# Context rows supplied already transposed by the host: the context load, its buffers and semaphores, the x transpose, and the Q/K/V projections that read them

A Trainium2 kernel in raw Bass, reviewed for correctness before it was run.

## The reference

~~~python
import numpy as np
import jax
import jax.numpy as jnp
def _softmax(x, axis=-1):
    return jax.nn.softmax(x, axis=axis)
def _gelu(x):
    return jax.nn.gelu(x, approximate=True)
def _silu(x):
    return jax.nn.silu(x)
def _sigmoid(x):
    return jax.nn.sigmoid(x)
def _layernorm(x, axis=-1, eps=1e-05):
    m = jnp.mean(x, axis=axis, keepdims=True)
    v = jnp.var(x, axis=axis, keepdims=True)
    return (x - m) / jnp.sqrt(v + eps)
def _scatter_add(tgt, idx, src, axis=0):
    return tgt.at[idx].add(src)
def _segment_sum(src, seg, n):
    return jax.ops.segment_sum(src, seg, n)
kernel_name = 'mk_xattn_ffn_d1_seqx_r4_355d5a'
def setup_inputs(seed: int=0):
    np.random.seed(seed)
    _w = jnp.asarray
    def _rec_inputs():
        import jax
        import jax.numpy as jnp
        _rk = jax.random.key(seed)
        x = -0.0002928 + 1 * jax.random.normal(jax.random.fold_in(_rk, 1), (32, 128, 256), jnp.float32)
        _lenS = 128 - jax.random.randint(jax.random.fold_in(_rk, 7), (32,), 0, max(1, 128 // 4) + 1, jnp.int32)
        _lenS2 = 128 - jax.random.randint(jax.random.fold_in(_rk, 8), (32,), 0, max(1, 128 // 4) + 1, jnp.int32)
        _ctx_1024P = jax.random.normal(jax.random.fold_in(_rk, 11), (32, 16, 256), jnp.float32)
        _ctx_1024c = jax.random.dirichlet(jax.random.fold_in(_rk, 511), 0.3 * jnp.ones((16,), jnp.float32), (32, 128))
        _ctx_1024t = jnp.einsum('bsk,bkd->bsd', _ctx_1024c, _ctx_1024P)
        _ctx_1024t = _ctx_1024t * jax.lax.rsqrt(jnp.mean(jnp.square(_ctx_1024t)) + 1e-12) * 0.953939
        ctx_1024 = -1.39393e-06 + 0.999914 * (_ctx_1024t + 0.3 * jax.random.normal(jax.random.fold_in(_rk, 611), (32, 128, 256), jnp.float32))
        return (x, ctx_1024)
    x, ctx_1024 = _rec_inputs()
    def _L0_xattn_setup():
        import jax, jax.numpy as jnp
        import numpy as np
        N_HEADS = 16
        D_MODEL = 256
        D_K = D_MODEL // N_HEADS
        B, T = (2, 512)
        key = jax.random.key(seed)
        ks = jax.random.split(key, 12)
        s = 1.0 / np.sqrt(D_MODEL)
        inp = {'q': jax.random.normal(ks[0], (B, T, D_MODEL), jnp.float32), 'k': jax.random.normal(ks[1], (B, T, D_MODEL), jnp.float32), 'v': jax.random.normal(ks[2], (B, T, D_MODEL), jnp.float32), 'Wq': jax.random.normal(ks[3], (D_MODEL, D_MODEL), jnp.float32) * s, 'bq': jax.random.normal(ks[4], (D_MODEL,), jnp.float32) * s, 'Wk': jax.random.normal(ks[5], (D_MODEL, D_MODEL), jnp.float32) * s, 'bk': jax.random.normal(ks[6], (D_MODEL,), jnp.float32) * s, 'Wv': jax.random.normal(ks[7], (D_MODEL, D_MODEL), jnp.float32) * s, 'bv': jax.random.normal(ks[8], (D_MODEL,), jnp.float32) * s, 'Wo': jax.random.normal(ks[9], (D_MODEL, D_MODEL), jnp.float32) * s, 'bo': jax.random.normal(ks[10], (D_MODEL,), jnp.float32) * s, 'alpha': jnp.ones((1, N_HEADS, 1, 1), jnp.float32) * 10.0}
        return inp
    _L0_xattn_all = _L0_xattn_setup()
    _L0_xattn_in = {k: v for k, v in _L0_xattn_all.items() if k in ('Wq', 'bq', 'Wk', 'bk', 'Wv', 'bv', 'Wo', 'bo', 'alpha')}
    del _L0_xattn_all
    def _L0_ffn_setup():
        import jax, jax.numpy as jnp
        import numpy as np
        B, T, D, H, E, K = (2, 1024, 256, 1024, 8, 2)
        key = jax.random.key(seed)
        ks = jax.random.split(key, 5)
        scale = 0.02
        x = jax.random.normal(ks[0], (B, T, D), dtype=jnp.float32)
        Wr = jax.random.normal(ks[1], (D, E), dtype=jnp.float32) * scale
        W1 = jax.random.normal(ks[2], (E, D, H), dtype=jnp.float32) * scale
        b1 = jnp.zeros((E, H), dtype=jnp.float32)
        W2 = jax.random.normal(ks[3], (E, H, D), dtype=jnp.float32) * scale
        b2 = jnp.zeros((E, D), dtype=jnp.float32)
        return {'x': x, 'Wr': Wr, 'W1': W1, 'b1': b1, 'W2': W2, 'b2': b2}
    _L0_ffn_all = _L0_ffn_setup()
    _L0_ffn_in = {k: v for k, v in _L0_ffn_all.items() if k in ('Wr', 'W1', 'b1', 'W2', 'b2')}
    del _L0_ffn_all
    return {'x': x, 'ctx_1024': ctx_1024, 'L0_xattn_Wq': _L0_xattn_in['Wq'], 'L0_xattn_bq': _L0_xattn_in['bq'], 'L0_xattn_Wk': _L0_xattn_in['Wk'], 'L0_xattn_bk': _L0_xattn_in['bk'], 'L0_xattn_Wv': _L0_xattn_in['Wv'], 'L0_xattn_bv': _L0_xattn_in['bv'], 'L0_xattn_Wo': _L0_xattn_in['Wo'], 'L0_xattn_bo': _L0_xattn_in['bo'], 'L0_xattn_alpha': _L0_xattn_in['alpha'], 'L0_ffn_Wr': _L0_ffn_in['Wr'], 'L0_ffn_W1': _L0_ffn_in['W1'], 'L0_ffn_b1': _L0_ffn_in['b1'], 'L0_ffn_W2': _L0_ffn_in['W2'], 'L0_ffn_b2': _L0_ffn_in['b2']}
def reference(x, ctx_1024, L0_xattn_Wq, L0_xattn_bq, L0_xattn_Wk, L0_xattn_bk, L0_xattn_Wv, L0_xattn_bv, L0_xattn_Wo, L0_xattn_bo, L0_xattn_alpha, L0_ffn_Wr, L0_ffn_W1, L0_ffn_b1, L0_ffn_W2, L0_ffn_b2):
    import jax
    import jax.numpy as jnp
    def _L0_xattn_ref(q, k, v, Wq, bq, Wk, bk, Wv, bv, Wo, bo, alpha):
        import jax, jax.numpy as jnp
        import numpy as np
        N_HEADS = 16
        D_MODEL = 256
        D_K = D_MODEL // N_HEADS
        B, T = (2, 512)
        Bsz, Tlen, _ = q.shape
        def proj(x, W, b):
            y = x @ W + b
            return y.reshape(Bsz, Tlen, N_HEADS, D_K).transpose(0, 2, 1, 3)
        qh = proj(q, Wq, bq)
        kh = proj(k, Wk, bk)
        vh = proj(v, Wv, bv)
        scores = jnp.einsum('bhqd,bhkd->bhqk', qh, kh)
        norm_q = jnp.linalg.norm(qh, axis=-1)
        norm_k = jnp.linalg.norm(kh, axis=-1)
        D_udps = (norm_q[..., :, None] + norm_k[..., None, :]) ** 2
        D_safe = jnp.where(D_udps == 0.0, jnp.inf, D_udps)
        scores = alpha * 4.0 * scores / D_safe
        attn = jax.nn.softmax(scores, axis=-1)
        out = jnp.einsum('bhqk,bhkd->bhqd', attn, vh)
        out = out.transpose(0, 2, 1, 3).reshape(Bsz, Tlen, D_MODEL)
        return out @ Wo + bo
    def _L0_ffn_ref(x, Wr, W1, b1, W2, b2):
        import jax, jax.numpy as jnp
        import numpy as np
        B, T, D, H, E, K = (2, 1024, 256, 1024, 8, 2)
        logits = jnp.einsum('btd,de->bte', x, Wr)
        probs = jax.nn.softmax(logits, axis=-1)
        w, idx = jax.lax.top_k(probs, K)
        w = w / jnp.sum(w, axis=-1, keepdims=True)
        dispatch = jnp.sum(jax.nn.one_hot(idx, E, dtype=x.dtype) * w[..., None], axis=-2)
        h = jax.nn.gelu(jnp.einsum('btd,edh->ebth', x, W1) + b1[:, None, None, :], approximate=False)
        y = jnp.einsum('ebth,ehd->ebtd', h, W2) + b2[:, None, None, :]
        out = jnp.einsum('ebtd,bte->btd', y, dispatch)
        return out
    x = x + _L0_xattn_ref(_layernorm(x, axis=-1), ctx_1024, ctx_1024, L0_xattn_Wq, L0_xattn_bq, L0_xattn_Wk, L0_xattn_bk, L0_xattn_Wv, L0_xattn_bv, L0_xattn_Wo, L0_xattn_bo, L0_xattn_alpha)
    x = x + _L0_ffn_ref(_layernorm(x, axis=-1), L0_ffn_Wr, L0_ffn_W1, L0_ffn_b1, L0_ffn_W2, L0_ffn_b2)
    return x
_drawn_inputs = setup_inputs
def setup_inputs(seed=0):
    import zlib
    import numpy as np
    out = dict(_drawn_inputs(seed))
    spreads = {'L0_xattn_alpha': (10.0, 0.2), 'L0_ffn_b1': (0.0, 0.362), 'L0_ffn_b2': (0.0, 0.1)}
    factors = {'L0_xattn_bk': 3.395}
    for name, (base, spread) in spreads.items():
        noise = np.random.default_rng([zlib.crc32(name.encode()), seed]).standard_normal(out[name].shape)
        drawn = base * np.exp(spread * noise) if base else spread * noise
        out[name] = jnp.asarray(drawn.astype(out[name].dtype))
    for name, factor in factors.items():
        out[name] = (out[name] * factor).astype(out[name].dtype)
    return out
~~~

## The kernel before

This version passed the check below.

Parts that the change does not touch are left out, as marked.

~~~python
from contextlib import ExitStack
import numpy as np
import concourse.bass as bass
from concourse import mybir
F32, BF16, F16, I32 = mybir.dt.float32, mybir.dt.bfloat16, mybir.dt.float16, mybir.dt.int32
ALU, ACT, AX = mybir.AluOpType, mybir.ActivationFunctionType, mybir.AxisListType
P = 128
NB, D, NH, DK = 32, 256, 16, 16
NP = NB // 2
T = NB * P
DC = D // P
NE, H = 8, 1024
HC = H // P
EPS = 1e-5
TWO = 2
SLOT = TWO * P
NSLOT = 2 * T // SLOT + NE - 1
REGION = T + SLOT
REC = D + NE + 1
NSPLIT = 3
STRIP = 32
RROWS = NSPLIT * STRIP
VC = 32
X_SCALE = 2.0 ** 11
QK_SCALE = 2.0 ** 12
ONE = 1 << 23
LN2 = float(np.log(2.0))
CHAINS = {
# ... lines 29 to 46 left out
PLACE = {event: (chain, i, len(events)) for chain, events in CHAINS.items() for i, event in enumerate(events)}
TURNS = [
# ... lines 49 to 57 left out
def build(nc, ctx, io):
    (x, c, wq, bq, wk, bk, wv, bv, wo, bo, alpha, wr, w1, b1, w2, b2, out) = io
    sems = {}
    def sig(event):
        name = PLACE[event][0] if event in PLACE else event
        if name not in sems:
            sems[name] = ctx.enter_context(nc.semaphore(name))
# ... lines 65 to 70 left out
    turns = [(what, it + d, freed, (it + d) // 2 + 1 if what == "rank" else it + d + 1 if b is None else 2 * (it + d) + b + 1)
             for it in range(-1, NP + 3) for what, d, freed, b in TURNS
             if 0 <= it + d < NP and (what != "rank" or (it + d) % 2)]
    turns.append(("cnt", 0, "cnt", 1))
    place = {(what, p): i for i, (what, p, _, _) in enumerate(turns)}
    xrec_d = nc.dram_tensor("xrec", [NE * REGION + SLOT, REC], I32).ap()
    w2s_d = nc.dram_tensor("w2s", [NE, P, 2 * HC * D], F16).ap()
    def alloc(stack, name, shape, dt):
        return stack.enter_context(nc.sbuf_tensor(name, shape, dt))
    def bank(name, shape, dt):
        return ctx.enter_context(nc.psum_tensor(name, shape, dt))
# ... lines 82 to 113 left out
    gen = [bank(f"gen{i}", [P, 512], F32) for i in range(3)]
    def turn(what, p):
        return gen[place[what, p] % 3]
    def turn_free(what, p):
        i = place[what, p] - 3
        return at(turns[i][2], turns[i][3])
    def pe_turn(pe, what, p):
        if place[what, p] >= 3:
            pe.wait_ge(*turn_free(what, p))
        return turn(what, p)
    with ExitStack() as a:
        wq_sb = alloc(a, "wq_sb", [P, DC, D], F32)
        wk_sb = alloc(a, "wk_sb", [P, DC, D], F32)
        wv_sb = alloc(a, "wv_sb", [P, DC, D], F32)
        wo_sb = alloc(a, "wo_sb", [P, DC, D], F32)
        wr_sb = alloc(a, "wr_sb", [P, DC, NE], F32)
# ... lines 130 to 132 left out
        bv_sb = alloc(a, "bv_sb", [P, D], F32)
        bv_wide = alloc(a, "bv_wide", [P, DC, P], F32)
        bo_sb = alloc(a, "bo_sb", [P, D], F32)
        al = alloc(a, "al", [P, NH], F32)
        amax = alloc(a, "amax", [P, 1], F32)
        abig = alloc(a, "abig", [P, 1], I32)
        arec = alloc(a, "arec", [P, 1], I32)
        escale = alloc(a, "escale", [P, 1], F32)
        colscale = alloc(a, "colscale", [P, 2 * NH], F32)
        signs = alloc(a, "signs", [P, 2 * NH], F32)
        idf = alloc(a, "idf", [P, P], F32)
        idb = alloc(a, "idb", [P, P], BF16)
        lstrict = alloc(a, "lstrict", [P, P], BF16)
        rank8 = alloc(a, "rank8", [P, 4, NE], F32)
        padrec = alloc(a, "padrec", [P, REC], I32)
        zrow = alloc(a, "zrow", [P, D], F32)
        mhalf = alloc(a, "mhalf", [P, 1], F32)
        io8 = alloc(a, "io8", [P, 4, NE], I32)
        tok = alloc(a, "tok", [P, 1], I32)
        wl = alloc(a, "wl", [P, 2048], F32)
        wst = alloc(a, "wst", [P, 2, 2048], F16)
        wss = alloc(a, "wss", [P, 1], F32)
        wdg = alloc(a, "wdg", [P, P], F32)
        wkk = alloc(a, "wkk", [P, 1], I32)
        wsc = alloc(a, "wsc", [P, 1], I32)
        wcl = alloc(a, "wcl", [P, 1], F32)
        pair = lambda name, shape, dt: [alloc(a, f"{name}{b}", shape, dt) for b in range(2)]
        xin, cin, xn = pair("xin", [P, D], F32), pair("cin", [P, D], F32), pair("xn", [P, D], F32)
        xct = pair("xct", [P, 2 * DC, P], F32)
        norm_bufs = {name: [[alloc(a, f"{name}{b}_{k}", [P, w], F32) for k, w in (("st6", 6), ("mv", 2), ("var", 1), ("rstd", 1))]
                            for b in range(2)] for name in ("ln", "lm")}
        qk = alloc(a, "qk", [P, 2, 2 * NH, DK], F32)
        qk2 = alloc(a, "qk2", [P, 2, 2 * NH, DK], F32)
        qu = pair("qu", [P, NH, DK], F32)
        ku = pair("ku", [P, 2, 2, 4, 2, DK], F32)
        n2 = alloc(a, "n2", [P, 2, 2 * NH], F32)
        na = {k: alloc(a, f"na_{k}", [P, 2, 2 * NH], I32 if k in ("mant", "ex") else F32)
              for k in ("mant", "ex", "exf", "ln", "ah", "y", "y2", "n2y2", "rn", "coef", "r1", "r2")}
        ar = alloc(a, "ar", [P, 2, 2, RROWS], BF16)
        qt, kt = pair("qt", [P, 2, P], F32), pair("kt", [P, 2, 2, P], F32)
        aq = pair("aq", [RROWS + NSPLIT, P], BF16)
        kbr = pair("kbr", [RROWS, P], BF16)
        uk = pair("uk", [RROWS + NSPLIT, NH * P], BF16)
        vz = pair("vz", [P, 2, NH, VC], F32)
        th, tw = pair("th", [P, 1024], F32), pair("tw", [P, 2, 4, P], F32)
        tm = pair("tm", [P, 8], F32)
        mhl = pair("mhl", [P, 2, 8], BF16)
        negb = alloc(a, "negb", [P, P], BF16)
        pt = pair("pt", [P, 2, 512], F32)
        osb = alloc(a, "osb", [P, 512], F32)
        rz = alloc(a, "rz", [P, 4, 4], F32)
        on = alloc(a, "on", [P, D], F32)
        ot = alloc(a, "ot", [P, DC, P], F32)
        xres, xb = pair("xres", [P, D], F32), pair("xb", [P, D], F32)
        x1 = pair("x1", [P, D], F32)
        xn2 = pair("xn2", [P, D], F32)
        xn2t = alloc(a, "xn2t", [P, DC, P], F32)
        rec = pair("rec", [P, 4, REC], I32)
        r = {k: alloc(a, f"r_{k}", [P, 4, NE], F32)
             for k in ("l", "q", "eq", "v", "oh1", "oh2", "w1", "w2", "pos", "m1", "m2")}
        rs = {k: alloc(a, f"rs_{k}", [P, 4], F32)
              for k in ("l1", "l2", "d", "e", "vm", "sm", "v1", "v2", "pos1", "pos2")}
        hot = alloc(a, "hot", [P, 4, NE], BF16)
        acc2 = alloc(a, "acc2", [P, 4, NE], BF16)
        idx = alloc(a, "idx", [P, 2, 4], I32)
        b1r = alloc(a, "b1r", [NE * HC, P], F32)
        b1q = alloc(a, "b1q", [P, NE, HC], F32)
        b1ss = alloc(a, "b1ss", [P, NE], F32)
        def weight_tile(which, ex, part):
            if which == 1:
                return w1s[:, ex:ex + 1, part, :, :].rearrange("p o k h -> p (o k h)")
            return wst[:, part, :]
        def slot_bcast(t):
            return t[0:1, :].unsqueeze(1).to_broadcast([1, NSLOT, NE])
        def sync_program(sp):
            for dst, src in ((wq_sb, wq), (wk_sb, wk), (wv_sb, wv), (wo_sb, wo), (wr_sb, wr)):
                sp.dma_start(dst[:, :, :], src.rearrange("(k q) n -> q k n", q=P)).then_inc(sig("set_w"), 16)
            sp.dma_start(b1r[:, :], b1.rearrange("e (m q) -> (e m) q", q=P)).then_inc(sig("set_w"), 16)
            def load(b, p):
                row = (2 * p + b) * P
                if p:
                    sp.wait_ge(*at(f"xn{b}", p))
                sp.dma_start(xin[b][:, :], x[row:row + P, :]).then_inc(sig(f"ldx{b}"), 16)
                if p:
                    sp.wait_ge(*at(f"xct{b}", p))
                sp.dma_start(cin[b][:, :], c[row:row + P, :]).then_inc(sig(f"ldc{b}"), 16)
            def residual(b, p):
                if p:
                    sp.wait_ge(*at(f"xb{b}", p))
                row = (2 * p + b) * P
                sp.dma_start(xres[b][:, :], x[row:row + P, :]).then_inc(sig(f"ldr{b}"), 16)
            def load_weights(p):
                if p:
                    sp.wait_ge(*at("wlo", p))
                if p < NE:
                    src = w1[p:p + 1, :, :].rearrange("o (k q) h -> q (o k) h", q=P)
                else:
                    src = w2[p - NE:p - NE + 1, :, :].rearrange("o (k q) h -> q (o k) h", q=P)
                sp.dma_start(wl[:, :].rearrange("q (k h) -> q k h", k=DC if p < NE else HC), src).then_inc(sig("ldw"), 16)
            def store_x1(b, p):
                sp.wait_ge(*at(f"x1{b}", p + 1))
                row = (2 * p + b) * P
                sp.dma_start(out[row:row + P, :], x1[b][:, :]).then_inc(sig(f"stx{b}"), 16)
            def flat_rows(p):
                for b in range(2):
                    sp.wait_ge(*at(f"rowk{b}", p + 1))
                    if p:
                        sp.wait_ge(*at(f"su{2 * b + 1}", p))
                    for s in range(NSPLIT):
                        dst = uk[b][RROWS + s:RROWS + s + 1, :].rearrange("o (j k) -> o j k", k=P)
                        sp.dma_start(dst, kbr[b][s * STRIP:s * STRIP + NH, :]).then_inc(sig(f"flat{b}"), 16)
            def store_w2(p):
                sp.wait_ge(*at("wlo", p + 1))
                sp.dma_start(w2s_d[p - NE:p - NE + 1, :, :].rearrange("o q h -> q (o h)"),
                             wst[:, :, :].rearrange("q s h -> q (s h)")).then_inc(sig("stw"), 16)
            for it in range(-2, NP + 2):
# ... lines 249 to 265 left out
                if it == -2:
                    sp.wait_ge(*at("set_pool", 4))
                    for i in range(TWO):
                        row = NE * REGION + i * P
                        sp.dma_start(xrec_d[row:row + P, :], padrec[:, :]).then_inc(sig("set_pad"), 16)
                    sp.wait_ge(*at("set_dve", 1))
                    sp.dma_start(out[T:T + P, :], zrow[:, :]).then_inc(sig("set_pad"), 16)
            sp.wait_ge(*at("cnt_i", 1))
            for e in range(0, NE, 2):
                row = sp.value_load(cnt_i[0:1, e:e + 1], min_val=0, max_val=T)
                sp.dma_start(xrec_d[bass.ds(row + e * REGION, SLOT), :].rearrange("(i q) w -> q i w", q=P),
                             padrec[:, :].unsqueeze(1).to_broadcast([P, TWO, REC])).then_inc(sig("pad_sp"), 16)
            sp.wait_ge(*dma("pad_sp", NE // 2))
            for b in range(2):
                sp.wait_ge(*dma(f"stx{b}", NP))
            sp.wait_ge(*dma("stw", NE))
            sp.wait_ge(*dma("set_pad", TWO + 1))
        def tensor_program(pe):
            pe.wait_ge(*at("set_pool", 2))
            pe.wait_ge(*dma("set_w", 6))
            pe.transpose(gen[0][:, 0:NE * HC], b1r[:, :], idf[0:NE * HC, 0:NE * HC]).then_inc(sig("set_bt"), 1)
            pe.wait_ge(*dma("set_v", 5))
            for k in range(DC):
                ins = pe.transpose(gen[2][:, k * P:(k + 1) * P], bv_sb[:, k * P:(k + 1) * P], idf[:, :])
            ins.then_inc(sig("set_bvt"), 1)
            pe.wait_ge(*at("set_dve", 2))
            pe.wait_ge(*at("set_b", 2))
            pe.matmul(pv_ps[:, 0:NE], ones_f[:, :], b1ss[:, :], start=True, stop=True).then_inc(sig("set_bs"), 1)
            pe.wait_ge(*at("set_bv", 1))
            for k in range(DC):
                ins = pe.matmul(gen[1][:, 0:D], bv_wide[:, k, :], wo_sb[:, k, :], start=(k == 0), stop=(k == DC - 1))
            ins.then_inc(sig("set_bvo"), 1)
            pe.wait_ge(*dma("set_uk", 2 * NSPLIT - 1))
            pe.wait_ge(*at("set_b", 3))
            pe.wait_ge(*at("set_bo", 1))
            def norm(b, p):
                g = pe_turn(pe, f"xct{b}", p)
                pe.wait_ge(*at(f"xn{b}", p + 1))
                pe.wait_ge(*dma(f"ldc{b}", p + 1))
                for i, src in enumerate((xn[b], cin[b])):
                    for k in range(DC):
                        o = (DC * i + k) * P
                        ins = pe.transpose(g[:, o:o + P], src[:, k * P:(k + 1) * P], idf[:, :])
                ins.then_inc(sig(f"xct{b}"), 1)
            def project(b, p):
                pe.wait_ge(*at(f"xce{b}", p + 1))
                g = pe_turn(pe, f"qk{b}", p)
                pe.matmul(g[:, :], ones_b[0:RROWS, :], bqp[:, :], start=True, stop=False)
                for i, w in ((0, wq_sb), (1, wk_sb)):
                    for k in range(DC):
                        ins = pe.matmul(g[:, i * D:(i + 1) * D], xct[b][:, DC * i + k, :], w[:, k, :],
                                        start=False, stop=(i == 1 and k == DC - 1))
                ins.then_inc(sig(f"qk{b}"), 1)
                g = pe_turn(pe, f"v{b}", p)
                for k in range(DC):
                    ins = pe.matmul(g[:, 0:D], xct[b][:, DC + k, :], wv_sb[:, k, :], start=(k == 0), stop=(k == DC - 1))
                ins.then_inc(sig(f"v{b}"), 1)
            def rows(p):
                pe.wait_ge(*at("parts", p + 1))
                gb = pe_turn(pe, "rows_t", p)[:, :].bitcast(BF16)
                for b in range(2):
                    for i in range(2):
                        o = (2 * b + i) * P
                        ins = pe.transpose(gb[0:RROWS, o:o + P], ar[:, b, i, :], idb[:, :])
                ins.then_inc(sig("rows_t"), 1)
            def stack(b, p):
                pe.wait_ge(*at("unit", p + 1))
                g = pe_turn(pe, f"qte{b}", p)
                for k in range(2):
                    src = qu[b][:, 8 * k:8 * k + 8, :].rearrange("p h d -> p (h d)")
                    ins = pe.transpose(g[:, k * P:(k + 1) * P], src, idf[:, :])
                ins.then_inc(sig(f"stq{b}"), 1)
                g = pe_turn(pe, f"kte{b}", p)
                for k in range(2):
                    for odd in range(2):
                        o = (2 * k + odd) * P
                        src = ku[b][:, k, odd, :, :, :].rearrange("p g s d -> p (g s d)")
                        ins = pe.transpose(g[:, o:o + P], src, idf[:, :])
                ins.then_inc(sig(f"stk{b}"), 1)
            def factors(n, p):
                b, h = divmod(n, 2)
                pe.wait_ge(*at(f"rowq{b}", p + 1))
                pe.wait_ge(*dma(f"flat{b}", NSPLIT * (p + 1)))
# ... lines 349 to 367 left out
            def turned(n, i, p):
# ... lines 369 to 372 left out
                for j in range(4):
                    pe.matmul(g[:, j * P:(j + 1) * P], tw[h][:, i, j, :], idf[:, :], is_transpose=True,
                              start=(j == 0), stop=False)
                if i == 0:
                    pe.wait_ge(*at(f"ml{n}", p + 1))
                for j in range(4):
                    for part in range(2):
                        m = mhl[h][:, part, 4 * i + j:4 * i + j + 1].to_broadcast([P, P])
                        ins = pe.matmul(g[:, j * P:(j + 1) * P], m, negb[:, :], start=False, stop=(j == 3 and part == 1))
                ins.then_inc(sig(f"tt{n}" if i else f"ta{n}"), 1)
            def values(n, p):
                b, h = divmod(n, 2)
                pe.wait_ge(*at(f"ve{b}", p + 1))
                if h == 0 and 2 * p + b:
                    pe.wait_ge(*at("osb", 2 * p + b))
                for i in range(2):
# ... lines 389 to 395 left out
            def heads_back(b, p):
                g = pe_turn(pe, f"ob{b}", p)
                pe.wait_ge(*at("osb", 2 * p + b + 1))
                for q in range(4):
                    ins = pe.transpose(g[:, q * P:(q + 1) * P], osb[:, q * P:(q + 1) * P], idf[:, :])
                ins.then_inc(sig("ob"), 1)
            def turn_on(b, p):
                g = pe_turn(pe, f"oc{b}", p)
                pe.wait_ge(*at("on", 2 * p + b + 1))
                for k in range(DC):
                    ins = pe.transpose(g[:, k * P:(k + 1) * P], on[:, k * P:(k + 1) * P], idf[:, :])
                ins.then_inc(sig("oc"), 1)
            def project_out(b, p):
# ... lines 409 to 413 left out
            def turn_y(b, p):
                g = pe_turn(pe, f"xu{b}", p)
                pe.wait_ge(*at(f"y{b}", p + 1))
                for k in range(DC):
                    ins = pe.transpose(g[:, k * P:(k + 1) * P], xn2[b][:, k * P:(k + 1) * P], idf[:, :])
                ins.then_inc(sig(f"xu{b}"), 1)
            def logits(b, p):
# ... lines 421 to 425 left out
            def ranks(p):
                g = pe_turn(pe, "rank", p)
                pe.wait_ge(*at("racc", p // 2 + 1))
                pe.matmul(g[:, 0:4 * NE], lstrict[:, :], hot[:, :, :].rearrange("p b e -> p (b e)"), start=True, stop=False)
                pe.matmul(g[:, 0:4 * NE], ones_b[:, :], acc2[:, :, :].rearrange("p b e -> p (b e)"),
                          start=False, stop=True).then_inc(sig("rank"), 1)
            def weight_products(p):
                pe.wait_ge(*dma("ldw", p + 1))
# ... lines 434 to 443 left out
            for it in range(-1, NP + 3):
# ... lines 445 to 487 left out
                if 0 <= it + 1 < NP:
                    norm(0, it + 1)
                if 0 <= it - 3 < NP and it % 2 == 0:
                    ranks(it - 3)
                if 0 <= it < NP:
# ... lines 493 to 503 left out
                    values(2, it - 1)
                if 0 <= it < NP:
                    factors(1, it)
                if 0 <= it - 1 < NP:
                    heads_back(0, it - 1)
                    values(3, it - 1)
                if 0 <= it < NP:
                    stack(1, it)
                if 0 <= it - 1 < NP:
                    turn_on(0, it - 1)
                if 0 <= it + 1 < NP:
                    project(1, it + 1)
            g = pe_turn(pe, "cnt", 0)
            pe.wait_ge(*at("racc", NP // 2))
            pe.matmul(g[:, 0:NE], ones_b[:, :], acc_cnt[:, :], start=True, stop=True).then_inc(sig("cnt_ps"), 1)
        def scalar_program(act):
            for dst, src, n in ((bqk[:, 0:D], bq, RROWS), (bqk[:, D:2 * D], bk, RROWS), (bv_sb[:, :], bv, P),
                                (bo_sb[:, :], bo, P), (al[:, :], alpha, P)):
                act.dma_start(dst, src.partition_broadcast(n)).then_inc(sig("set_v"), 16)
            act.wait_ge(*at("set_pool", 2))
            for b in range(2):
                for i in range(b == 0, NSPLIT):
                    act.dma_start(uk[b][i * STRIP:(i + 1) * STRIP, :], uk[0][0:STRIP, :]).then_inc(sig("set_uk"), 16)
            act.wait_ge(*at("set_a", 6))
            def x_turned(b, p):
                act.wait_ge(*at(f"xct{b}", p + 1))
                if p:
                    act.wait_ge(*at(f"v{b}", p))
                act.activation(xct[b][:, :, :], turn(f"xct{b}", p)[:, :].rearrange("p (a t) -> p a t", t=P),
                               ACT.Copy).then_inc(sig(f"xce{b}"), 1)
            def v_out(b, p):
                act.wait_ge(*at(f"v{b}", p + 1))
                if p >= 2:
                    act.wait_ge(*at(f"pv{2 * b + 1}", p - 1))
                act.activation(vz[b][:, p % 2, :, 0:DK], turn(f"v{b}", p)[:, 0:D].rearrange("p (h d) -> p h d", d=DK),
                               ACT.Copy).then_inc(sig(f"ve{b}"), 1)
            def squares(b, p):
                act.wait_ge(*at(f"qk{b}", p + 1))
                if p:
                    act.wait_ge(*at(f"n2{b}", p))
                g = turn(f"qk{b}", p)[:, :].rearrange("p (h d) -> p h d", d=DK)
                act.activation(qk2[:, b, :, :], g, ACT.Square).then_inc(sig(f"sq{b}"), 1)
                if p:
                    act.wait_ge(*at("unit", p))
                act.activation(qk[:, b, :, :], g, ACT.Copy).then_inc(sig(f"qke{b}"), 1)
            def norm_ln(p):
                act.wait_ge(*at("mant", p + 1))
                act.activation(na["ln"][:, :, :], na["mant"][:, :, :].bitcast(F32), ACT.Ln).then_inc(sig("nln"), 1)
            def norm_exp(p):
                act.wait_ge(*at("ah", p + 1))
                act.activation(na["y"][:, :, :], na["ah"][:, :, :], ACT.Exp, scale=-1.0).then_inc(sig("ny"), 1)
            def stack(b, p):
                act.wait_ge(*at(f"stq{b}", p + 1))
                if p:
                    act.wait_ge(*at(f"su{2 * b + 1}", p))
                act.activation(qt[b][:, :, :], turn(f"qte{b}", p)[:, 0:2 * P].rearrange("p (j t) -> p j t", t=P),
                               ACT.Copy).then_inc(sig(f"qte{b}"), 1)
                act.wait_ge(*at(f"stk{b}", p + 1))
                act.activation(kt[b][:, :, :, :].rearrange("p k o t -> p (k o t)"), turn(f"kte{b}", p)[:, :],
                               ACT.Copy).then_inc(sig(f"kte{b}"), 1)
            def factors(n, p):
# ... lines 565 to 571 left out
            def turned(n, i, p):
                act.wait_ge(*at(f"tt{n}" if i else f"ta{n}", p + 1))
                if n >= 2 or p:
                    act.wait_ge(*at(f"pv{n ^ 2}", p + 1 if n >= 2 else p))
                act.activation(pt[n % 2][:, i, :], turn(f"ex{n}{i}", p)[:, :], ACT.Exp,
                               scale=escale[:, :]).then_inc(sig(f"ex{n}{i}"), 1)
            def heads_out(b, p):
# ... lines 579 to 582 left out
            def o_turned(b, p):
                act.wait_ge(*at("oc", 2 * p + b + 1))
                if 2 * p + b:
                    act.wait_ge(*at("wo", 2 * p + b))
                act.activation(ot[:, :, :], turn(f"oc{b}", p)[:, 0:D].rearrange("p (k t) -> p k t", t=P),
                               ACT.Copy).then_inc(sig("ote"), 1)
            def record_high(b, p):
# ... lines 590 to 594 left out
                if 2 * p + b:
                    act.wait_ge(*at("lg", 2 * p + b))
                act.activation(xn2t[:, :, :], turn(f"xu{b}", p)[:, 0:D].rearrange("p (k t) -> p k t", t=P),
                               ACT.Copy).then_inc(sig("xue"), 1)
            def route_exp(p):
# ... lines 600 to 607 left out
            for it in range(-1, NP + 2):
# ... lines 609 to 622 left out
                if 0 <= it + 1 < NP:
                    x_turned(1, it + 1)
                if 0 <= it - 2 < NP and it % 2:
                    route_exp(it - 2)
                if 0 <= it < NP:
# ... lines 628 to 658 left out
            for e in range(1, NE, 2):
                row = act.value_load(cnt_i[0:1, e:e + 1], min_val=0, max_val=T)
                act.dma_start(xrec_d[bass.ds(row + e * REGION, SLOT), :].rearrange("(i q) w -> q i w", q=P),
                              padrec[:, :].unsqueeze(1).to_broadcast([P, TWO, REC])).then_inc(sig("pad_act"), 16)
            act.wait_ge(*dma("pad_act", NE // 2))
        def vector_program(dve):
            steps = 0
            def step(ins):
# ... lines 667 to 669 left out
                dve.wait_ge(sig("own"), steps)
            def exponent(src, dst):
                step(dve.tensor_scalar(dst, src.bitcast(I32), 23, None, ALU.logical_shift_right))
                step(dve.tensor_scalar(dst, dst, 129.0, None, ALU.add))
                step(dve.tensor_scalar(dst, dst, 1, None, ALU.logical_shift_right))
# ... lines 675 to 709 left out
            for i in range(NSPLIT):
                row = slice(i * STRIP, i * STRIP + 1)
                dve.tensor_copy(bqt[:, :], bqk[:, :]).then_inc(sig("set_p"), 1)
                dve.wait_ge(*at("set_p", 2 * i + 2))
                dve.tensor_copy(bqp[row, :], bqt[row, :])
                dve.tensor_tensor(bqk[:, :], bqk[:, :], bqt[:, :], ALU.subtract).then_inc(sig("set_p"), 1)
                dve.wait_ge(*at("set_p", 2 * i + 3))
# ... lines 717 to 736 left out
            dve.wait_ge(*at("set_e", 2))
            def statistics(src, b, name):
                st6, mv, var, rstd = norm_bufs[name][b]
                step(dve.bn_stats(st6[:, :], src))
                step(dve.bn_aggr(mv[:, :], st6[:, :]))
                dve.tensor_scalar(var[:, :], mv[:, 1:2], EPS, 1.0 if name == "ln" else X_SCALE ** -2, ALU.add,
                                  ALU.mult).then_inc(sig(f"{name}{b}ve"), 1)
            def means(b, p):
                dve.wait_ge(*dma(f"ldx{b}", p + 1))
                if p:
                    dve.wait_ge(*at(f"xn{b}", p))
                statistics(xin[b][:, :], b, "ln")
            def squares(b, p):
                dve.wait_ge(*at(f"sq{b}", p + 1))
# ... lines 751 to 791 left out
            def rows(p):
                gb = turn("rows_t", p)[:, :].bitcast(BF16)
                dve.wait_ge(*at("rows_t", p + 1))
                for b in range(2):
# ... lines 796 to 815 left out
            def heads_back(b, p):
                m = 2 * p + b + 1
                g = turn(f"ob{b}", p)[:, :].rearrange("p (q j c) -> p q j c", q=4, j=4)
                dve.wait_ge(*at("ob", m))
                dve.reciprocal(rz[:, :, :], g[:, :, :, DK]).then_inc(sig("rz"), 1)
# ... lines 821 to 829 left out
            def residual(b, p):
                dve.wait_ge(*at("wo", 2 * p + b + 1))
                dve.wait_ge(*at(f"xb{b}", p + 1))
                if p:
                    dve.wait_ge(*dma(f"stx{b}", p))
                    dve.wait_ge(*at(f"y{b}", p))
                dve.tensor_tensor(x1[b][:, :], turn(f"wo{b}", p)[:, 0:D], xb[b][:, :], ALU.add).then_inc(sig(f"x1{b}"), 1)
                dve.wait_ge(*at(f"x1{b}", p + 1))
                statistics(x1[b][:, :], b, "lm")
            def logits(b, p):
                dve.wait_ge(*at("lg", 2 * p + b + 1))
                if p >= 2:
                    dve.wait_ge(*at("racc", p // 2))
                dve.tensor_scalar(r["l"][:, 2 * (p % 2) + b, :], turn(f"lg{b}", p)[:, 0:NE], 1.0 / X_SCALE, None,
                                  ALU.mult).then_inc(sig(f"rl_{b}"), 1)
            wide = lambda t: rs[t][:, :].unsqueeze(2).to_broadcast([P, 4, NE])
            f = lambda t: r[t][:, :, :]
            def best(src, i):
                top, oh = f"l{i}", f"oh{i}"
                step(dve.tensor_reduce(rs[top][:, :], f(src), AX.X, ALU.max))
# ... lines 850 to 897 left out
            def weight_diagonal(p):
                dve.wait_ge(*at("wgr", p + 1))
                dve.tensor_tensor(wdg[:, :], turn("wgr", p)[:, 0:P], idf[:, :], ALU.mult).then_inc(sig("wdg"), 1)
                dve.wait_ge(*at("wdg", p + 1))
                if p:
# ... lines 903 to 911 left out
            def weight_exponent(p):
                dst = k1 if p < NE else k2
                dve.wait_ge(*at("wsum", p + 1))
                dve.tensor_scalar(wcl[:, :], turn("wsum", p)[:, 0:1], 2.0 ** -60, None, ALU.max).then_inc(sig("wcl"), 1)
                dve.wait_ge(*at("wcl", p + 1))
                exponent(wcl[:, :], wkk[:, :])
# ... lines 918 to 961 left out
            dve.wait_ge(*at("cnt_ps", 1))
            dve.tensor_copy(cnt_f[:, :], turn("cnt", 0)[:, 0:NE]).then_inc(sig("cnt"), 1)
            dve.wait_ge(*at("cnt", 1))
            dve.tensor_copy(cnt_i[:, :], cnt_f[:, :]).then_inc(sig("cnt_i"), 1)
# ... lines 966 to 987 left out
        def gpsimd_program(pool):
# ... lines 989 to 994 left out
            pool.wait_ge(*at("set_pool", 1))
            for m in (idf, idb, id16):
                pool.affine_select(out=m[:, :], in_=m[:, :], compare_op=ALU.not_equal, fill=1.0, base=0,
                                   pattern=[[-1, P]], channel_multiplier=1).then_inc(sig("set_select"), 1)
# ... lines 999 to 1013 left out
            def norm(b, p):
# ... lines 1015 to 1018 left out
                if p:
                    pool.wait_ge(*at(f"xct{b}", p))
                pool.tensor_scalar(xn[b][:, :], xin[b][:, :], mv[:, 0:1], rstd[:, :], ALU.subtract,
                                   ALU.mult).then_inc(sig(f"xn{b}"), 1)
            def norm_again(b, p):
                _, mv, var, rstd = norm_bufs["lm"][b]
# ... lines 1025 to 1046 left out
            def record_low(b, p):
                pool.wait_ge(*at(f"rh{b}", p + 1))
                row = rec[p // 2 % 2][:, 2 * (p % 2) + b, :].bitcast(F16)
                pool.tensor_tensor(row[:, D:2 * D], xn2[b][:, :], row[:, 0:D], ALU.subtract).then_inc(sig(f"rl{b}"), 1)
            def units(p):
                pool.wait_ge(*at("coef", p + 1))
                for b in range(2):
                    pool.wait_ge(*at(f"qke{b}", p + 1))
                    if p:
                        pool.wait_ge(*at(f"stk{b}", p))
                    pool.tensor_tensor(qu[b][:, :, :], qk[:, b, 0:NH, :],
                                       na["coef"][:, b, 0:NH].unsqueeze(2).to_broadcast([P, NH, DK]), ALU.mult)
                    for odd in range(2):
                        of = lambda t: t.rearrange("p (k g) -> p k g", k=2)
                        ins = pool.tensor_tensor(
                            ku[b][:, :, odd, :, odd, :],
                            qk[:, b, NH + odd:2 * NH:2, :].rearrange("p (k g) d -> p k g d", k=2),
                            of(na["coef"][:, b, NH + odd:2 * NH:2]).unsqueeze(3).to_broadcast([P, 2, 4, DK]), ALU.mult)
                ins.then_inc(sig("unit"), 1)
# ... lines 1066 to 1074 left out
            for it in range(-2, NP + 3):
# ... lines 1076 to 1082 left out
                if 0 <= it < NP:
                    split_max(0, it)
                if 0 <= it - 3 < NP and it % 2 == 0:
                    scatter(it - 3)
                if 0 <= it - 1 < NP:
# ... lines 1088 to 1112 left out
    U = 8
    AHEAD = 7
    HB = 2
    QS = HC // HB
    with ExitStack() as f:
# ... lines 1118 to 1131 left out
        def sync_slots(sp):
            def load(s):
                j = s % U
                if s >= U:
                    sp.wait_ge(*dma(f"add{j}", TWO * (s // U)))
                row = sp.value_load(slot_row[0:1, s:s + 1], min_val=0, max_val=NE * REGION)
                sp.dma_start(rb[j][:, :, :], xrec_d[bass.ds(row, SLOT), :].rearrange("(i q) w -> q i w", q=P)
                             ).then_inc(sig(f"ldrec{j}"), 16)
            sp.wait_ge(*at("tables", 1))
# ... lines 1141 to 1148 left out
        def tensor_slots(pe):
# ... lines 1150 to 1159 left out
            def first_product(s, ex):
                for q in range(QS):
# ... lines 1162 to 1164 left out
                    for m in range(q * HB, (q + 1) * HB):
                        o = (m % HB) * SLOT
                        terms = [(k, wp, xp) for k in range(DC) for wp, xp in ((0, 0), (0, 1), (1, 0))]
                        for t, (k, wp, xp) in enumerate(terms):
                            w = w1s[:, bass.ds(ex, 1), wp, k, m * P:(m + 1) * P].rearrange("p o h -> p (o h)")
                            ins = pe.matmul(hbank[q][:, o:o + SLOT], w, xt[s % 2][:, xp, k, :],
                                            start=(t == 0), stop=(t == len(terms) - 1))
                    ins.then_inc(sig("mm1"), 1)
            def second_product(s, ex):
# ... lines 1174 to 1177 left out
                for i in range(TWO):
                    for m in range(HC):
                        if m % HB == 0:
                            pe.wait_ge(*at("lo", QS * s + m // HB + 1))
                        for t, (wp, hp) in enumerate(((0, 0), (0, 1), (1, 0))):
                            w = w2s[:, bass.ds(ex, 1), wp, m, :].rearrange("p o d -> p (o d)")
                            ins = pe.matmul(y[:, i, :], hs[s % 2][:, hp, m, i * P:(i + 1) * P], w,
                                            start=(m == 0 and t == 0), stop=(m == HC - 1 and t == 2))
                ins.then_inc(sig("mm2"), 1)
            pe.wait_ge(*at("tables", 1))
# ... lines 1188 to 1277 left out
                    pool.indirect_dma_start(
                        out[:, :], bass.IndirectOffsetOnAxis(ap=rb[j][:, i, D + NE:D + NE + 1], axis=0),
                        yw[s % 2][:, i, :], None, compute_op=ALU.add).then_inc(sig(f"add{j}"), 16)
            for j in range(U):
                pool.wait_ge(*dma(f"add{j}", TWO * ((NSLOT - 1 - j) // U + 1)))
        with nc.Block() as block:
            @block.tensor
            def _(eng): tensor_slots(eng)
            @block.scalar
            def _(eng): scalar_slots(eng)
            @block.vector
            def _(eng): vector_slots(eng)
            @block.gpsimd
            def _(eng): gpsimd_slots(eng)
            @block.sync
            def _(eng): sync_slots(eng)
INPUTS = ["x", "ctx_1024", "L0_xattn_Wq", "L0_xattn_bq", "L0_xattn_Wk", "L0_xattn_bk", "L0_xattn_Wv", "L0_xattn_bv",
          "L0_xattn_Wo", "L0_xattn_bo", "L0_xattn_alpha", "L0_ffn_Wr", "L0_ffn_W1", "L0_ffn_b1", "L0_ffn_W2",
          "L0_ffn_b2"]
def kernel(**inputs):
    from concourse import bacc
    from concourse.bass_utils import run_bass_kernel_spmd
    nc = bacc.Bacc("TRN2", target_bir_lowering=False, num_devices=1)
    arrays, args = {}, []
    for name in INPUTS:
        a = np.asarray(inputs[name])
        shape = (T, D) if name in ("x", "ctx_1024") else (NH,) if name == "L0_xattn_alpha" else a.shape
        arrays[name] = np.ascontiguousarray(a.reshape(shape))
        args.append(nc.dram_tensor(name, shape, F32, kind="ExternalInput").ap())
    args.append(nc.dram_tensor("out", (T + P, D), F32, kind="ExternalOutput").ap())
    with ExitStack() as ctx:
        build(nc, ctx, args)
    result = run_bass_kernel_spmd(nc, [arrays], core_ids=[0])
    return result.results[0]["out"][:T].reshape(NB, P, D)
~~~

## The change

The keys and values need the context with its features on partitions, and the kernel was making that layout with two PE transposes and a wider ScalarE copy per sequence. The host now lays out each sequence of `ctx_1024` as [feature within chunk, chunk, token], so one plain DMA lands the stationary operand ready for use. `cin` becomes two halves per `b`, chosen by `p % 2`, with one DMA semaphore per half, and `xct` shrinks to the normalised x alone. PE and ScalarE lose work, and the context load no longer gates the x transpose.

~~~diff
--- before.py
+++ after.py
@@ -156,10 +156,11 @@
         wkk = alloc(a, "wkk", [P, 1], I32)
         wsc = alloc(a, "wsc", [P, 1], I32)
         wcl = alloc(a, "wcl", [P, 1], F32)
         pair = lambda name, shape, dt: [alloc(a, f"{name}{b}", shape, dt) for b in range(2)]
-        xin, cin, xn = pair("xin", [P, D], F32), pair("cin", [P, D], F32), pair("xn", [P, D], F32)
-        xct = pair("xct", [P, 2 * DC, P], F32)
+        xin, xn = pair("xin", [P, D], F32), pair("xn", [P, D], F32)
+        cin = pair("cin", [P, 2, DC, P], F32)
+        xct = pair("xct", [P, DC, P], F32)
         norm_bufs = {name: [[alloc(a, f"{name}{b}_{k}", [P, w], F32) for k, w in (("st6", 6), ("mv", 2), ("var", 1), ("rstd", 1))]
                             for b in range(2)] for name in ("ln", "lm")}
         qk = alloc(a, "qk", [P, 2, 2 * NH, DK], F32)
         qk2 = alloc(a, "qk2", [P, 2, 2 * NH, DK], F32)
@@ -212,11 +213,11 @@
                 row = (2 * p + b) * P
                 if p:
                     sp.wait_ge(*at(f"xn{b}", p))
                 sp.dma_start(xin[b][:, :], x[row:row + P, :]).then_inc(sig(f"ldx{b}"), 16)
-                if p:
-                    sp.wait_ge(*at(f"xct{b}", p))
-                sp.dma_start(cin[b][:, :], c[row:row + P, :]).then_inc(sig(f"ldc{b}"), 16)
+                if p >= 2:
+                    sp.wait_ge(*at(f"v{b}", p - 1))
+                sp.dma_start(cin[b][:, p % 2, :, :].rearrange("q k t -> q (k t)"), c[row:row + P, :]).then_inc(sig(f"ldc{b}_{p % 2}"), 16)
             def residual(b, p):
                 if p:
                     sp.wait_ge(*at(f"xb{b}", p))
                 row = (2 * p + b) * P
@@ -300,26 +301,24 @@
             pe.wait_ge(*at("set_bo", 1))
             def norm(b, p):
                 g = pe_turn(pe, f"xct{b}", p)
                 pe.wait_ge(*at(f"xn{b}", p + 1))
-                pe.wait_ge(*dma(f"ldc{b}", p + 1))
-                for i, src in enumerate((xn[b], cin[b])):
-                    for k in range(DC):
-                        o = (DC * i + k) * P
-                        ins = pe.transpose(g[:, o:o + P], src[:, k * P:(k + 1) * P], idf[:, :])
+                for k in range(DC):
+                    ins = pe.transpose(g[:, k * P:(k + 1) * P], xn[b][:, k * P:(k + 1) * P], idf[:, :])
                 ins.then_inc(sig(f"xct{b}"), 1)
             def project(b, p):
                 pe.wait_ge(*at(f"xce{b}", p + 1))
                 g = pe_turn(pe, f"qk{b}", p)
                 pe.matmul(g[:, :], ones_b[0:RROWS, :], bqp[:, :], start=True, stop=False)
-                for i, w in ((0, wq_sb), (1, wk_sb)):
-                    for k in range(DC):
-                        ins = pe.matmul(g[:, i * D:(i + 1) * D], xct[b][:, DC * i + k, :], w[:, k, :],
-                                        start=False, stop=(i == 1 and k == DC - 1))
+                for k in range(DC):
+                    pe.matmul(g[:, 0:D], xct[b][:, k, :], wq_sb[:, k, :], start=False, stop=False)
+                pe.wait_ge(*dma(f"ldc{b}_{p % 2}", p // 2 + 1))
+                for k in range(DC):
+                    ins = pe.matmul(g[:, D:2 * D], cin[b][:, p % 2, k, :], wk_sb[:, k, :], start=False, stop=(k == DC - 1))
                 ins.then_inc(sig(f"qk{b}"), 1)
                 g = pe_turn(pe, f"v{b}", p)
                 for k in range(DC):
-                    ins = pe.matmul(g[:, 0:D], xct[b][:, DC + k, :], wv_sb[:, k, :], start=(k == 0), stop=(k == DC - 1))
+                    ins = pe.matmul(g[:, 0:D], cin[b][:, p % 2, k, :], wv_sb[:, k, :], start=(k == 0), stop=(k == DC - 1))
                 ins.then_inc(sig(f"v{b}"), 1)
             def rows(p):
                 pe.wait_ge(*at("parts", p + 1))
                 gb = pe_turn(pe, "rows_t", p)[:, :].bitcast(BF16)
@@ -527,10 +526,10 @@
             act.wait_ge(*at("set_a", 6))
             def x_turned(b, p):
                 act.wait_ge(*at(f"xct{b}", p + 1))
                 if p:
-                    act.wait_ge(*at(f"v{b}", p))
-                act.activation(xct[b][:, :, :], turn(f"xct{b}", p)[:, :].rearrange("p (a t) -> p a t", t=P),
+                    act.wait_ge(*at(f"qk{b}", p))
+                act.activation(xct[b][:, :, :], turn(f"xct{b}", p)[:, 0:D].rearrange("p (a t) -> p a t", t=P),
                                ACT.Copy).then_inc(sig(f"xce{b}"), 1)
             def v_out(b, p):
                 act.wait_ge(*at(f"v{b}", p + 1))
                 if p >= 2:
@@ -1301,8 +1300,10 @@
     arrays, args = {}, []
     for name in INPUTS:
         a = np.asarray(inputs[name])
         shape = (T, D) if name in ("x", "ctx_1024") else (NH,) if name == "L0_xattn_alpha" else a.shape
+        if name == "ctx_1024":
+            a = a.reshape(NB, P, DC, P).transpose(0, 3, 2, 1)
         arrays[name] = np.ascontiguousarray(a.reshape(shape))
         args.append(nc.dram_tensor(name, shape, F32, kind="ExternalInput").ap())
     args.append(nc.dram_tensor("out", (T + P, D), F32, kind="ExternalOutput").ap())
     with ExitStack() as ctx:
~~~

## The check

The check is the build for the chip, then a run in the instruction-level simulator with its race detector on. The run must end, and the outputs must be finite and agree with the reference within bounds. The ways it can end:

A. it passes
B. a data race: two accesses to the same memory (SBUF, PSUM or DRAM) that nothing orders, a PSUM bank conflict among them
C. a semaphore race: a wait that different increments can meet, or an increment or clear that is not ordered with a wait and can change what the wait sees
D. deadlock or hang: instructions wait on each other for ever, whether the build finds the cycle, the simulator stops, or the run times out
E. NaN or inf turns up in an output or on the way
F. wrong values: finite, but they differ from the reference by more than the check allows
G. a read of memory that was never written or still holds another tile's data, or an access out of bounds
H. the build refuses the kernel: no space, an operand or instruction that the hardware rules do not allow, or a check of the builder such as low-precision accumulation
I. the chip stops the program with an error

## The review, before the run

**Layout.** The host computes `a.reshape(NB, P, DC, P).transpose(0, 3, 2, 1)`, which maps (n, t, k, q) to (n, q, k, t). Flattened to (4096, 256), row `n*128 + q` and column `k*128 + t` hold c[n, t, k*128+q]. The load of `c[row:row + P, :]` into `cin[b][:, p % 2, :, :]` viewed as `q (k t)` therefore puts feature q of chunk k on partition q, with tokens along the free dimension. That is what the old `xct[b][:, DC + k, :]` held, and `wk_sb` and `wv_sb` are still split as `(k q) n`. `ascontiguousarray` follows, so the strided host view is copied. The shown code reads `c` only in `load`.

**`cin` reuse.** The SP DMA writes and the PE reads, in the K and V matmuls. Load p overwrites the half used by trip p-2. It waits `at(f"v{b}", p - 1)`, which is the V group's last matmul of trip p-2. The K matmuls precede that on the same in-order engine. p = 0 and p = 1 touch fresh halves and need no wait.

**DMA counts.** There is one semaphore per half. Project p waits `dma(f"ldc{b}_{p % 2}", p // 2 + 1)`: p = 0 and 1 want one load, p = 2 and 3 want two, p = 15 wants eight, and each half receives eight loads. Load p on a semaphore is issued after v of trip p-2, and that trip had already waited for the previous load on the same semaphore. Only one DMA is in flight per semaphore. A single `ldc{b}` would have let two loads mix, a hazard the Trainium skill's "DMA: Bandwidth & Descriptors" page describes.

**`xct` reuse.** ScalarE writes it, and only the Q matmuls read it now. `x_turned` waits `at(f"qk{b}", p)`, signalled by the last K matmul of trip p-1, after both Q matmuls. V no longer reads `xct`, so the earlier wait on `v{b}` is not needed. The wait on `xct{b}` at p + 1 also follows the whole of project(p-1) in PE order.

**Deadlock.** Every new edge was already implied. PE used to need the context in `norm(b, p)` and now needs it later, in `project(b, p)`. SP used to wait for `xct` of trip p-1 and now waits for `v` of trip p-2, which PE issues earlier. The new wait falls inside an open accumulation group, but the load it waits for does not depend on that group.

**Chained semaphores.** No increment of `xct`, `xce`, `qk` or `v` was moved, and PE and ScalarE issue order is unchanged. The dropped ScalarE edge is implied by the PE order of v(p-1) before xct(p), so a shared counter keeps its order.

**PSUM.** The x turn writes columns 0:256 and `x_turned` reads `[:, 0:D]`, so no unwritten columns are read. The turn list and its freeing events are untouched. In `project` the bias matmul still covers all 512 columns with `start=True`. The four products accumulate with `start=False`, and only the last K product carries `stop`. Accumulation follows the written bits, as the Trainium skill's "PSUM — Partial Sum Buffer" page states.

**Space and shapes.** Per partition, the `cin` pair grows from 2 KiB to 4 KiB and the `xct` pair shrinks from 4 KiB to 2 KiB, so the total is unchanged. `cin[b][:, p % 2, k, :]` is a contiguous [128, 128] fp32 operand. All 128 partitions and 256 columns are loaded before use.

**Numerics.** The same fp32 values reach the same fp32 matmuls in the same K order, with a transpose and a copy removed.

**Least trusted.** Two more semaphores exist than before: four `ldc` names in place of two. `CHAINS` shows the author merges events to save them, and the total cannot be counted with lines omitted. The core has 256, of which some are reserved. A rough count of the visible names, before merging, stays below 200, and the kernel before passed with two fewer, so a refusal is unlikely. A hidden use of `ldc{b}` or of the old `cin` shape is the other small risk.

A 0.90, B 0.03, C 0.015, D 0.015, E 0.005, F 0.01, G 0.005, H 0.015, I 0.005

Forecast: A

## The result

The version passed the check. It also gave the right result on a Trainium2 chip.

## An earlier try

An earlier version of this change failed with a semaphore race:

~~~text
SemaphoreRace: PE (I-78) waits for semaphore $117 ldc1 >= 16, which can be met by SP (I-11655) (incremented it to 16) and also by SP (I-11666) (incremented it to 32): on hardware the wait may pass after either.
~~~

From that version to this one:

~~~diff
--- before.py
+++ after.py
@@ -210,19 +210,19 @@
                 sp.dma_start(dst[:, :, :], src.rearrange("(k q) n -> q k n", q=P)).then_inc(sig("set_w"), 16)
             sp.dma_start(b1r[:, :], b1.rearrange("e (m q) -> (e m) q", q=P)).then_inc(sig("set_w"), 16)
             def load(b, p):
                 row = (2 * p + b) * P
                 if p:
                     sp.wait_ge(*at(f"xn{b}", p))
                 sp.dma_start(xin[b][:, :], x[row:row + P, :]).then_inc(sig(f"ldx{b}"), 16)
                 if p >= 2:
                     sp.wait_ge(*at(f"v{b}", p - 1))
-                sp.dma_start(cin[b][:, p % 2, :, :].rearrange("q k t -> q (k t)"), c[row:row + P, :]).then_inc(sig(f"ldc{b}"), 16)
+                sp.dma_start(cin[b][:, p % 2, :, :].rearrange("q k t -> q (k t)"), c[row:row + P, :]).then_inc(sig(f"ldc{b}_{p % 2}"), 16)
             def residual(b, p):
                 if p:
                     sp.wait_ge(*at(f"xb{b}", p))
                 row = (2 * p + b) * P
                 sp.dma_start(xres[b][:, :], x[row:row + P, :]).then_inc(sig(f"ldr{b}"), 16)
             def load_weights(p):
                 if p:
                     sp.wait_ge(*at("wlo", p))
                 if p < NE:
@@ -305,19 +305,19 @@
                 for k in range(DC):
                     ins = pe.transpose(g[:, k * P:(k + 1) * P], xn[b][:, k * P:(k + 1) * P], idf[:, :])
                 ins.then_inc(sig(f"xct{b}"), 1)
             def project(b, p):
                 pe.wait_ge(*at(f"xce{b}", p + 1))
                 g = pe_turn(pe, f"qk{b}", p)
                 pe.matmul(g[:, :], ones_b[0:RROWS, :], bqp[:, :], start=True, stop=False)
                 for k in range(DC):
                     pe.matmul(g[:, 0:D], xct[b][:, k, :], wq_sb[:, k, :], start=False, stop=False)
-                pe.wait_ge(*dma(f"ldc{b}", p + 1))
+                pe.wait_ge(*dma(f"ldc{b}_{p % 2}", p // 2 + 1))
                 for k in range(DC):
                     ins = pe.matmul(g[:, D:2 * D], cin[b][:, p % 2, k, :], wk_sb[:, k, :], start=False, stop=(k == DC - 1))
                 ins.then_inc(sig(f"qk{b}"), 1)
                 g = pe_turn(pe, f"v{b}", p)
                 for k in range(DC):
                     ins = pe.matmul(g[:, 0:D], cin[b][:, p % 2, k, :], wv_sb[:, k, :], start=(k == 0), stop=(k == DC - 1))
                 ins.then_inc(sig(f"v{b}"), 1)
             def rows(p):
                 pe.wait_ge(*at("parts", p + 1))
~~~

## Which parts matter

Each of these was run through the same check:

- the change without its part at lines 216 to 218 (from `if p:`) of the kernel before: was refused by the build ("AssertionError: in_.size() = 32768, out.size() = 65536 in_.shape = (128, 256), out.shape = (128, 2, 2, 128) /   line 1110, in build: @block.sync /   line 1111, in _: def _(eng): sync_program(eng)")
- the change without its part at lines 314 to 317 (from `for i, w in ((0, wq_sb), (1, wk_sb)):`) of the kernel before: was refused by the build ("IndexError: index 2 for dimension 1 is out of range [0, 2) for [128, 2, 128]. Note bass does not support negative indexing. /   line 1101, in build: @block.tensor /   line 1102, in _: def _(eng): tensor_program(eng)")
- the change without its part at lines 321 to 321 (from `ins = pe.matmul(g[:, 0:D], xct[b][:, DC + k, :], wv_sb[:, k, :], start`) of the kernel before: was refused by the build ("IndexError: index 2 for dimension 1 is out of range [0, 2) for [128, 2, 128]. Note bass does not support negative indexing. /   line 1102, in build: @block.tensor /   line 1103, in _: def _(eng): tensor_program(eng)")

## Why

The change turns `cin` from one buffer per `b` into two halves. Two context loads for the same `b` may now be in flight together, and three things must hold.

**Which load has landed.** The earlier try had the same halves and the same `v{b}` wait, but one semaphore `ldc{b}` and the wait `dma(f"ldc{b}", p + 1)`. It failed with `PE (I-78) waits for semaphore $117 ldc1 >= 16`, which SP could meet by incrementing to 16 or to 32.

Each load adds 16. The increments to 16 and 32 therefore belong to the first and second loads for `b = 1`, trips 0 and 1. `if p >= 2:` puts no reuse wait before either. The remaining wait, on `xn{b}`, concerns x only and says nothing about the context.

In the kernel before, load p waited for `xct{b}` of trip p-1, and PE reached that only after waiting for that trip's context. The old wait thus also kept one load in flight per semaphore. Moving the context wait out of `norm` and adding a half removed that second effect.

The present version signals `ldc{b}_{p % 2}` and waits for `p // 2 + 1`. Loads 0, 2, 4 and on share one semaphore, and 1, 3, 5 and on the other. Load p is issued after V of trip p-2, and PE waited for load p-2 before K of that trip. The next increment on a semaphore is therefore always ordered after the wait for the previous one. With NP = 16, each semaphore gets eight loads, and the last wait asks for eight.

**When a half may be overwritten.** `sp.wait_ge(*at(f"v{b}", p - 1))` waits for V of trip p-2, the last reader of that half; K of the same trip comes earlier on PE. Waiting for `qk{b}` at the same count could leave the V matmuls reading while the DMA writes, a data race unless a wait in the lines left out orders them (not run).

**When `xct` may be overwritten.** Only the Q matmuls read it now. The increment on `qk{b}` sits on the last K matmul, after both Q matmuls, so `act.wait_ge(*at(f"qk{b}", p))` covers them. No run shown tests whether this wait is needed beside the wait on `xct{b}`, which by the review's reading also comes later on PE (part of the PE loop is left out).

**Layout.** `.transpose(0, 3, 2, 1)` puts feature q on the row and `k * 128 + t` on the column, which is what `cin[b][:, p % 2, k, :]` expects. A slip such as `(0, 2, 3, 1)` would still reshape to `(T, D)`, so no shape check would see it, and the values would be wrong (not run).

**Runs with a part left out.**
- The old load failed on size: 32768 elements in against 65536 out.
- The old K projection and the old V projection each failed with `index 2 for dimension 1 is out of range [0, 2)`, because `xct` now has only DC = 2 chunks.

These show that the new shapes tie the load and the projections together. All three stopped in the build, so they say nothing about ordering. The present version's ordering rests on its pass with the race detector on. The semaphore split rests on the earlier failure, and the earlier-to-present diff changes only the two `ldc` lines.

No run removes the host transpose or the `x_turned` edit.

## On a chip

This version also gave the right result on a Trainium2 chip, as stated with the result, so the layout was right there and no ordering fault showed in the result. One right run cannot by itself rule out a rare overlap. On the `ldc` waits, the Trainium skill's "DMA: Bandwidth & Descriptors" page says only the full count of 16 means the data has landed and that two DMAs in flight on one semaphore can satisfy a wait early; by the code, the present version keeps one in flight on each.

## The review in hindsight

The forecast was right. The deciding step was the DMA count: it found that load p on a given semaphore is issued after V of trip p-2, and that this trip "had already waited for the previous load on the same semaphore". It added that "A single `ldc{b}` would have let two loads mix". That is the fault the earlier try shows, with the first wait met by an increment to 16 or to 32.

The `cin` reuse argument named the right reader: V is the last user of a half, and K precedes it on PE. The layout was worked out index by index instead of being trusted because the shapes agree, which matters because a wrong permutation would have had the same shape.

One point was closed more weakly than the rest. The number of semaphores was settled by "A rough count of the visible names", not by a count. The pass settles it.

## What to carry to other kernels

When a buffer goes from one slot to two, look for waits that also kept a single DMA in flight on a semaphore. If the new reuse wait allows two loads at once, one running count can be met by the wrong load; give each slot its own semaphore, recount the waits per slot, and check that the next load on each semaphore is issued after the wait for the load before it. Check the first trips separately, because they have no reuse wait and are where the earlier try's race was reported.
